# A change to a kernel

A Trainium2 kernel in raw Bass. Each change is traced through the code before it is run; then its result is given, and at the end why.

## The kernel

This version passes the check below. Parts that the changes do not touch are left out, as marked.

~~~python
from contextlib import ExitStack
from collections import namedtuple
import concourse.bass as bass
from concourse import mybir
ALU = mybir.AluOpType
ACT = mybir.ActivationFunctionType
AX = mybir.AxisListType
F32 = mybir.dt.float32
F16 = mybir.dt.float16
BF16 = mybir.dt.bfloat16
IMAGES, C, H, W = 8, 128, 64, 64
WIN = 8
TOK = WIN * WIN
HEADS = 8
DH = C // HEADS
STRIPS = H // WIN
SW = WIN * W
PAIRS = SW // (2 * TOK)
# ... lines 19 to 24 left out
DF = 512
FB = DF // C
# ... lines 27 to 33 left out
PER = STRIPS // 2
Unit = namedtuple("Unit", "kind half par no pairs body crosses image i")
def attention_conv(nc, x, wq, wk, wv, wf, bias_rows, gains, shifts, b1, w1, w2, convw, bn, consts, out):
    with ExitStack() as ctx:
        def sb(name, shape, dt=F32):
            return ctx.enter_context(nc.sbuf_tensor(name, shape, dt))
        def bank(name):
            return ctx.enter_context(nc.psum_tensor(name, [128, 512], F32))
        def sem(name):
            return ctx.enter_context(nc.semaphore(name))
        self_out = nc.dram_tensor("self_out", (IMAGES * STRIPS, C, SW), F32, kind="Internal").ap()
        ffn_out = nc.dram_tensor("ffn_out", (IMAGES, C, H * W), F32, kind="Internal").ap()
        wq_sb, wk_sb, wv_sb, wf_sb = (sb(n, [128, 2, C]) for n in ("wq_sb", "wk_sb", "wv_sb", "wf_sb"))
        w1_sb = sb("w1_sb", [128, DF])
        w2_sb = sb("w2_sb", [128, FB, C])
# ... lines 49 to 53 left out
        ident = sb("ident", [128, 128])
# ... lines 55 to 57 left out
        ones2 = sb("ones2", [2, 128], F16)
        brow_f = sb("brow_f", [1, 3 * C])
        brow_hi = sb("brow_hi", [1, 3 * C], F16)
        brow_lo = sb("brow_lo", [1, 3 * C], F16)
        brow = sb("brow", [2, 3, PAIRS, C], F16)
        half_neg = sb("half_neg", [128, PAIRS])
        eps = sb("eps", [128, PAIRS])
        xself = sb("xself", [128, 2, SW])
        xcross = sb("xcross", [128, 2, SW])
        xpatch = sb("xpatch", [128, 2, SW])
# ... lines 68 to 74 left out
        vb = sb("vb", [128, 2, PAIRS * 4, VC])
        negmax = sb("negmax", [128, 2, 8], BF16)
        negmax_b = sb("negmax_b", [128, 2, 8, TOK], BF16)
        prob = sb("prob", [128, 2, 512])
        rden = sb("rden", [128, 2, 4, 2])
        onorm = sb("onorm", [128, 2, PAIRS, C])
        oT = sb("oT", [128, SW])
        stats = sb("stats", [128, PAIRS, 6])
        mv = sb("mv", [128, PAIRS, 2])
# ... lines 84 to 89 stand in the diff
        low_out = sb("low_out", [128, LT])
        kvpad = sb("kvpad", [128, KP, KP])
        xf = sb("xf", [128, SW])
        hid = sb("hid", [128, FB, SW])
        x2 = sb("x2", [128, 2, SW])
        smap = sb("smap", [128, MAP, MAP], BF16)
        yconv = sb("yconv", [128, IMAGES * H * W], F16)
        ystats = sb("ystats", [128, IMAGES * STRIPS, 6])
# ... lines 98 to 106 stand in the diff
        s_xcross = [sem("s_xcross0"), sem("s_xcross1")]
        s_self_stored = [sem("s_self_stored0"), sem("s_self_stored1")]
        s_x2_stored = [sem("s_x2_stored0"), sem("s_x2_stored1")]
# ... lines 110 to 115 left out
        s_rstd = sem("s_rstd")
        s_rstd2 = sem("s_rstd2")
# ... lines 118 to 121 left out
        s_qhi = sem("s_qhi")
        s_qm_hi = sem("s_qm_hi")
        s_qm_lo = sem("s_qm_lo")
# ... lines 125 to 131 stand in the diff
        s_aggr = sem("s_aggr")
        s_gather = sem("s_gather")
        s_xn = sem("s_xn")
        s_xt = sem("s_xt")
        s_xt_out = sem("s_xt_out")
        s_max = sem("s_max")
        s_neg = sem("s_neg")
# ... lines 139 to 144 stand in the diff
        s_hid = sem("s_hid")
        s_relu = sem("s_relu")
        s_y2 = sem("s_y2")
        s_stats2 = sem("s_stats2")
        s_mv2 = sem("s_mv2")
        s_var2 = sem("s_var2")
        s_xn2 = sem("s_xn2")
        s_xt2 = sem("s_xt2")
        s_x2 = sem("s_x2")
        s_sign = sem("s_sign")
# ... lines 155 to 168 left out
        def pair_at(units, n):
            for u in units:
                if u is None or n < u.pairs:
                    return None if u is None else (u, n)
                n -= u.pairs
        def head(do, u, low):
            if low is not None and u.kind == "cross":
                do("apply", low)
                do("spread", low)
                do("pad_low", low)
                low = None
            do("gather", u)
# ... lines 181 to 210 stand in the diff
                    if unit_of is not None:
                        for stage in tables[unit_of.kind][distance].get(k, ((), (), ()))[place]:
                            if stage != "conv":
                                do(stage, unit_of)
                            elif not narrow and not (type(unit_of.i) is int and unit_of.i + unit_of.half == 0):
                                do("conv", unit_of, unit_of.i * 2 + (unit_of.half - 1))
                            elif narrow and unit_of.half == 1:
                                do("conv", unit_of, unit_of.i)
            for k in range(u.pairs):
                nxt = pair_at((u, after), k + 1)
                over = pair_at((u, after), k + 2)
                ends(k, 0)
                if nxt:
                    do("scores", *nxt)
                if over:
                    do("rough", *over)
# ... lines 227 to 237 stand in the diff
            def body(i):
                units = units_at(i)
                earlier = units_at(i - 1)[-2:] if not (type(i) is int and i == 0) else [None, None]
                later = units_at(i + 1)[0] if not (type(i) is int and i == PER - 1) else None
# ... lines 242 to 246 left out
            with fori(0, PER - 2) as i:
                body(i + 1)
            body(PER - 1)
            return units_at(PER - 1)[-2:]
        def finish(do, older, last, low):
            if last.kind == "self":
                for stage in ("turn", "project", "apply", "spread", "pool"):
                    do(stage, last)
# ... lines 255 to 268 stand in the diff
                return
# ... lines 270 to 283 stand in the diff
            do("scores", low, 0)
            do("rough", low, 1)
            end()
            do("scores", low, 1)
            end()
            do("weigh", low, 0)
            end()
            do("weigh", low, 1)
            if last.kind == "cross":
# ... lines 293 to 298 stand in the diff
            if last.kind == "cross":
                do("conv", last, STRIPS - 1)
        def walk(fori, do):
            per_image = 2 * STRIPS + 1
            older, last = strips_of_image(do, fori, None, lambda i: [
                unit("self", h, h, i * 2 + h, i, 0, 0, i) for h in range(2)])
            low = unit("low", 0, 0, STRIPS, 0, 0, 0, 0)
            finish(do, older, last, low)
            with fori(0, IMAGES - 1) as n:
                def pairs_of_units(i):
                    no = n * per_image + (i * 4 + (STRIPS + 1))
                    bc = n * PER + i
                    return [unit("self" if u % 2 == 0 else "cross", u // 2, u % 2, no + u,
                                 bc + PER if u % 2 == 0 else bc, bc * 2 + u // 2, n, i) for u in range(4)]
                low = unit("low", 0, 0, n * per_image + STRIPS, n, n * STRIPS, n, 0)
                older, last = strips_of_image(do, fori, low, pairs_of_units)
                finish(do, older, last, unit("low", 0, 0, n * per_image + (3 * STRIPS + 1), n + 1,
                                             n * STRIPS + STRIPS, n, 0))
            low = unit("low", 0, 0, (IMAGES - 1) * per_image + STRIPS, IMAGES - 1, (IMAGES - 1) * STRIPS,
                       IMAGES - 1, 0)
            older, last = strips_of_image(do, fori, low, lambda i: [
                unit("cross", h, h, i * 2 + (h + STRIPS + 1 + (IMAGES - 1) * per_image), i + (IMAGES - 1) * PER,
                     (i + (IMAGES - 1) * PER) * 2 + h, IMAGES - 1, i) for h in range(2)])
            finish(do, older, last, None)
        def convolved(u):
            if type(u.image) is int:
                return u.image * STRIPS + (2 * PER - 2 if type(u.i) is int and u.i * 2 + u.half == STRIPS - 1 else u.i)
            if type(u.i) is int and u.i == 0:
                return u.image * STRIPS
            return u.image * STRIPS + (u.i * 2 + (u.half - 1))
        def telling(stages):
            return lambda stage, *what: stages[stage](*what) if stage in stages else None
        def loads_after(u):
            if u.kind == "low" or (type(u.no) is int and u.no < 2):
                return None
            narrow = type(u.image) is int
            if type(u.i) is int and u.i == 0:
                return u.no - (1 if narrow else 2)
            return u.no - (1 if narrow else 3)
        def step(u):
            return PAIRS // u.pairs
        def pair_no(u, k):
            return u.no * PAIRS + k * step(u)
        def query_source(u):
            return xlow[:, :] if u.kind == "low" else (xself if u.kind == "self" else xcross)[:, u.half, :]
        def key_source(u):
            return xpatch[:, u.half, :] if u.kind == "cross" else query_source(u)
        def which(u):
            return 1 if u.kind == "cross" else 0
        block = ctx.enter_context(nc.Block())
        setup_loads = []
        for m in range(2):
            setup_loads += [(wq_sb[:, m, :], wq[m]), (wk_sb[:, m, :], wk[m]), (wv_sb[:, m, :], wv[m])]
            setup_loads += [(wf_sb[64 * h2:64 * h2 + 64, m, :], wf[m][h2]) for h2 in range(2)]
        setup_loads += [
            (w1_sb[:, :], w1), (w2_sb[:, :, :], w2.rearrange("(b f) n -> f b n", b=FB)), (b1_sb[:, :], b1),
            (gain[:, :], gains), (shift[:, :], shifts), (bn_sb[:, :], bn), (ident[:, :], consts[:, 0:128]),
            (headmask[:, :], consts[:, 128:132]), (half_neg[:, :], consts[:, 132:136]),
            (eps[:, :], consts[:, 264:268]),
            (ones2_f[:, :], consts[0:2, 136:264]), (brow_f[:, :], bias_rows),
            (hid[:, 0:3, :].rearrange("p a b -> p (a b)")[:, 0:TAPS * C], convw)]
        @block.sync
        def _(sp):
            for to, src in setup_loads:
                sp.dma_start(to, src).then_inc(s_setup, 16)
            sp.wait_ge(s_prep_v, 2)
            for r in range(PAIRS):
                for part, src in ((0, brow_hi), (1, brow_lo)):
                    sp.dma_start(brow[part:part + 1, :, r, :],
                                 src[:, :].rearrange("p (a c) -> p a c", a=3)).then_inc(s_brow, 16)
# ... lines 369 to 375 stand in the diff
                if u.kind == "cross":
                    sp.wait_ge(s_self_stored[u.half], u.body * 16 + 16)
                    sp.dma_start(xcross[:, u.half, :], self_out[strip, :, :].rearrange("a c t -> (a c) t")
                                 ).then_inc(s_xcross[u.half], 16)
            walk(nc.sync.Fori, telling({"queries": load_tokens}))
            for h in range(2):
                sp.wait_ge(s_x2_stored[h], 16 * IMAGES * PER)
            def chunk(dram, image, q):
                return dram[bass.ds(image, 1), :, q * CHUNK:(q + 1) * CHUNK].rearrange("a c t -> (a c) t")
            def load(image, q):
                sp.wait_ge(s_last_out[q], image * 16)
                sp.dma_start(lastx[:, q, :], chunk(ffn_out, image, q)).then_inc(s_last_in[q], 16)
            def store(image, q):
                sp.wait_ge(s_sum, image * CHUNKS + q + 1)
                sp.dma_start(chunk(out, image, q), lastx[:, q, :]).then_inc(s_last_out[q], 16)
            for q in range(CHUNKS):
                load(0, q)
            with nc.sync.Fori(0, IMAGES - 1) as i:
# ... lines 394 to 400 left out
            for q in range(CHUNKS):
                sp.wait_ge(s_last_out[q], 16 * IMAGES)
        @block.tensor
        def _(pe):
            mm = nc.tensor.matmul
            def project(u, kind):
                w = (wq_sb if kind == "q" else wk_sb)[:, which(u), :]
                src = (query_source(u) if kind == "q" else key_source(u)).rearrange(
# ... lines 409 to 414 left out
                last.then_inc(s_q if kind == "q" else s_k, 1)
            def project_q(u):
                if u.kind == "self":
                    pe.wait_ge(s_xself_in[u.half], u.body * 16 + 16)
                elif u.kind == "cross":
# ... lines 420 to 422 left out
                pe.wait_ge(s_proj_free, u.no * 3)
                project(u, "q")
            def project_k(u):
                if u.kind == "cross":
                    pe.wait_ge(s_xpatch, u.body * 2 + (u.half + 1))
                pe.wait_ge(s_proj_free, u.no * 3 + 1)
                project(u, "k")
            def project_v(u):
                pe.wait_ge(s_proj_free, u.no * 3 + 2)
                src = key_source(u)
                for p in range(u.pairs):
                    last = mm(ps_proj[:, C * p:C * p + C], src[:, C * p:C * p + C], wv_sb[:, which(u), :],
                              start=True, stop=True, skip_group_check=True)
                last.then_inc(s_v, 1)
            def rough_scores(u, k):
                if k == 0:
                    pe.wait_ge(s_qm_hi, u.no + 1)
                    pe.wait_ge(s_khi, u.no + 1)
                for j in range(4):
                    a = (j // 2) * u.pairs + k
                    last = mm(ps_max[:, 128 * j:128 * j + 128],
                              qm_hi[:, u.par, a, 2 * (j % 2):2 * (j % 2) + 2, :].rearrange("p h t -> p (h t)"),
                              ks_hi[:, u.par, a, :, :].rearrange("p w t -> p (w t)"),
# ... lines 446 to 452 stand in the diff
                for g in range(2):
                    a = g * u.pairs + k
                    for n, (kk, qq) in enumerate(((ks_hi, qm_hi), (ks_hi, qm_lo), (ks_lo, qm_hi))):
                        mm(ps[:, 256 * g:256 * g + 256], kk[:, u.par, a, :, :].rearrange("p w t -> p (w t)"),
                           qq[:, u.par, a, :, :].rearrange("p h t -> p (h t)"),
                           start=(g == 0 and n == 0), stop=False, skip_group_check=True)
                pe.wait_ge(s_negb, pair_no(u, k) + step(u))
                for j in range(4):
                    last = mm(ps[:, 128 * j:128 * j + 128],
                              negmax_b[:, k % 2, 2 * j:2 * j + 2, :].rearrange("p w t -> p (w t)"),
                              identb[:, :], start=False, stop=True, skip_group_check=True)
                last.then_inc(s_s, step(u))
            def weigh(u, k):
                if k == 0:
                    pe.wait_ge(s_proj_free, u.no * 3 + 3)
                pe.wait_ge(s_prob, pair_no(u, k) + step(u))
                pe.wait_ge(s_on, pair_no(u, k))
                for j in range(4):
                    last = mm(ps_o[:, VC * j:VC * j + VC], prob[:, k % 2, 128 * j:128 * j + 128],
                              vb[:, u.par, 4 * k + j, :], start=True, stop=True, skip_group_check=True)
                last.then_inc(s_pv, step(u))
# ... lines 474 to 506 stand in the diff
                    pe.wait_ge(s_yconv, convolved(u))
                pe.wait_ge(s_relu, u.crosses * FB + b)
                if b < FB:
# ... lines 510 to 525 stand in the diff
                pe.wait_ge(s_yconv, u.image * STRIPS + strip)
                for t in range(TAPS):
                    dy, dx = t // 3, t % 3
                    last = mm(ps_hid[:, :].rearrange("p (r w) -> p r w", r=WIN), convs[:, t, :],
                              smap[:, bass.ds(strip * WIN + dy, WIN), dx:dx + W],
                              start=(t == 0), stop=(t == TAPS - 1), skip_group_check=True)
                last.then_inc(s_conv, 1)
            pe.wait_ge(s_setup, 16 * len(setup_loads))
            pe.wait_ge(s_brow, 16 * 2 * PAIRS)
            pe.wait_ge(s_prep_v, 3)
            pe.wait_ge(s_prep_a, 1)
# ... lines 537 to 543 stand in the diff
                "out": turn_out, "conv": conv}))
        @block.scalar
        def _(act):
            activation = nc.scalar.activation
            def take_q(u):
# ... lines 549 to 554 stand in the diff
                                      qc_hi[:, 0:a * TOK].rearrange("p (a t) -> p a t", a=a), ACT.Identity,
                                      scale=headmask[:, h:h + 1])
                last.then_inc(s_qm_hi, 1)
            def take_k(u):
                act.wait_ge(s_k, u.no + 1)
                a = 2 * u.pairs
                for win in range(2):
                    r = slice(64 * win, 64 * win + 64)
                    last = activation(ks_hi[r, u.par, 0:a, win, :],
                                      ps_proj[r, 0:a * TOK].rearrange("p (a t) -> p a t", a=a), ACT.Identity)
                last.then_inc(s_khi, 1)
            def take_v(u):
                act.wait_ge(s_v, u.no + 1)
                a = 4 * u.pairs
                for win in range(2):
                    r = slice(64 * win, 64 * win + 64)
                    last = activation(vb[r, u.par, 0:a, 32 * win:32 * win + 32],
                                      ps_proj[r, 0:a * 32].rearrange("p (a t) -> p a t", a=a), ACT.Identity)
# ... lines 573 to 579 stand in the diff
                src = ps_t[:, 0:n].rearrange("p (a h t) -> p a h t", h=2, t=TOK)
                to = oT[:, 0:n].rearrange("p (a w t) -> p a w t", w=2, t=TOK)
                for win in range(2):
                    for h2 in range(2):
                        last = activation(to[64 * h2:64 * h2 + 64, :, win, :], src[64 * win:64 * win + 64, :, h2, :],
                                          ACT.Identity)
                last.then_inc(s_oT, 1)
            def take_output(u):
                act.wait_ge(s_xt, u.no + 1)
                if u.kind == "self":
                    act.wait_ge(s_self_stored[u.half], u.body * 16)
                    act.wait_ge(s_colsum, u.body * 2 + u.half)
                    to = xa[:, u.half, :]
                elif u.kind == "cross":
                    to = xf[:, :]
                else:
                    act.wait_ge(s_kv0, u.body)
                    to = low_out[:, :]
                m = which(u)
                activation(to, ps_t[:, 0:u.pairs * C], ACT.Identity, bias=shift[:, m:m + 1],
                           scale=gain[:, m:m + 1]).then_inc(s_xt_out, 1)
            def store_self(u):
                act.wait_ge(s_xt_out, u.no + 1)
                act.dma_start(self_out[bass.ds(u.body * 2 + u.half, 1), :, :].rearrange("a c t -> (a c) t"),
                              xa[:, u.half, :]).then_inc(s_self_stored[u.half], 16)
            def take_hidden(u, b):
                act.wait_ge(s_hid, u.crosses * FB + b + 1)
                activation(hid[:, b, :], ps_hid[:, :], ACT.Relu, bias=b1_sb[:, b:b + 1]).then_inc(s_relu, 1)
            def take_out(u):
                act.wait_ge(s_xt2, u.crosses + 1)
                act.wait_ge(s_x2_stored[u.half], u.body * 16)
                src = ps_t[:, :].rearrange("p (v r w) -> p v r w", v=WIN, r=WIN)
                activation(x2[:, u.half, :].rearrange("p (r v w) -> p v r w", r=WIN, v=WIN), src, ACT.Identity,
                           bias=shift[:, 2:3], scale=gain[:, 2:3]).then_inc(s_x2, 1)
                act.wait_ge(s_conv, u.image * STRIPS)
                rows = smap[:, bass.ds(u.i * 2 * WIN + (u.half * WIN + 1), WIN), 1:1 + W]
                activation(rows.rearrange("p r (v w) -> p v r w", v=WIN), src, ACT.Sign,
                           bias=shift[:, 2:3], scale=gain[:, 2:3]).then_inc(s_sign, 1)
                act.wait_ge(s_x2, u.crosses + 1)
                act.dma_start(ffn_out[bass.ds(u.image, 1), :, bass.ds(u.i * 2 * SW + u.half * SW, SW)
                                      ].rearrange("a c t -> (a c) t"),
                              x2[:, u.half, :]).then_inc(s_x2_stored[u.half], 16)
            def take_conv(u, strip):
                act.wait_ge(s_conv, u.image * STRIPS + (strip + 1))
                activation(yconv[:, bass.ds(u.image * H * W + strip * SW, SW)], ps_hid[:, :], ACT.Identity
                           ).then_inc(s_yconv, 1)
            act.wait_ge(s_setup, 16 * len(setup_loads))
            activation(convs[:, :, :].rearrange("p a b -> p (a b)"),
                       hid[:, 0:3, :].rearrange("p a b -> p (a b)")[:, 0:TAPS * C], ACT.Sign).then_inc(s_prep_a, 1)
            act.wait_ge(s_prep_v, 3)
# ... lines 630 to 636 stand in the diff
                "conv": take_conv}))
            act.wait_ge(s_bnab, 3)
            with nc.scalar.Fori(0, IMAGES) as i:
                for q in range(CHUNKS):
                    act.wait_ge(s_sum, i * CHUNKS + (q - 1) if q else i * CHUNKS)
                    activation(lasty[:, q % 2, :], yconv[:, bass.ds(i * H * W + q * CHUNK, CHUNK)], ACT.Identity,
                               bias=bnv[:, 6:7], scale=bnv[:, 4:5]).then_inc(s_affine, 1)
        @block.vector
        def _(dve):
            v = nc.vector
            def split_q(u):
                dve.wait_ge(s_qhi, u.no + 1)
                a = 2 * u.pairs
# ... lines 650 to 655 stand in the diff
                                           qc_lo[:, 0:a * TOK].rearrange("p (a t) -> p a t", a=a),
                                           headmask[:, h:h + 1], None, ALU.mult)
                last.then_inc(s_qm_lo, 1)
            def split_k(u):
                dve.wait_ge(s_khi, u.no + 1)
                a = 2 * u.pairs
                for win in range(2):
                    r = slice(64 * win, 64 * win + 64)
                    last = v.tensor_tensor(ks_lo[r, u.par, 0:a, win, :],
                                           ps_proj[r, 0:a * TOK].rearrange("p (a t) -> p a t", a=a),
                                           ks_hi[r, u.par, 0:a, win, :], ALU.subtract)
                last.then_inc(s_proj_free, 1)
            def maxima(u, k):
                dve.wait_ge(s_max, pair_no(u, k) + step(u))
                v.tensor_reduce(negmax[:, k % 2, :], ps_max[:, :].rearrange("p (a t) -> p a t", t=TOK), AX.X,
                                ALU.max, negate=True).then_inc(s_neg, step(u))
                dve.wait_ge(s_neg, pair_no(u, k) + step(u))
                v.tensor_copy(negmax_b[:, k % 2, :, :],
                              negmax[:, k % 2, :].unsqueeze(2).to_broadcast([128, 8, TOK])
                              ).then_inc(s_negb, step(u))
            def normalise(u, k):
                dve.wait_ge(s_pv, pair_no(u, k) + step(u))
                blocks = ps_o[:, 0:4 * VC].rearrange("p (j c) -> p j c", j=4)
                v.reciprocal(rden[:, k % 2, :, :], blocks[:, :, 64:66]).then_inc(s_rden, step(u))
                dve.wait_ge(s_rden, pair_no(u, k) + step(u))
                for h2 in range(2):
                    r = slice(64 * h2, 64 * h2 + 64)
                    last = v.tensor_tensor(
                        onorm[r, u.par, k, :].rearrange("p (w j d) -> p j w d", w=2, j=4),
# ... lines 685 to 714 stand in the diff
                dve.wait_ge(s_pooled, strip)
                v.tensor_reduce(colsum[:, :], xa[:, u.half, :].rearrange("p (a f) -> p a f", f=DOWN), AX.X,
                                ALU.add).then_inc(s_colsum, 1)
                dve.wait_ge(s_colsum, strip + 1)
                v.tensor_reduce(low_sum[:, bass.ds(u.i * 2 + u.half, 1), :].rearrange("p a (w c) -> p (a w) c", c=2),
                                colsum[:, :].rearrange("p (w r c) -> p w c r", r=DOWN, c=2), AX.X,
                                ALU.add).then_inc(s_pooled, 1)
            def make_low(low):
                dve.wait_ge(s_pooled, low.body * STRIPS + STRIPS)
                q = LH // WIN
                for wi in range(q):
                    last = v.tensor_scalar(
                        xlow[:, :].rearrange("p (a b s t) -> p a b s t", a=q, b=q, s=4)[:, wi, :, :, :],
                        low_sum[:, 4 * wi:4 * wi + 4, :].rearrange("p s (b t) -> p b s t", b=q),
                        1.0 / (DOWN * DOWN), None, ALU.mult)
                last.then_inc(s_xlow, 1)
            def pad_low(low):
                dve.wait_ge(s_xt_out, low.no + 1)
                dve.wait_ge(s_xpatch, low.body * STRIPS)
                q = LH // WIN
                for wi in range(q):
                    for wj in range(q):
                        src = low_out[:, :].rearrange("p (a s v r c) -> p a s v r c", a=q * q, s=4, v=4, r=2)
                        for r in range(2):
                            rows = kvpad[:, WIN * wi:WIN * wi + WIN, WIN * wj:WIN * wj + WIN]
                            last = v.tensor_copy(
                                rows.rearrange("p (s r) (v c) -> p s r v c", r=2, c=2)[:, :, r, :, :],
                                src[:, q * wi + wj, :, :, r, :])
# ... lines 743 to 747 left out
            def conv_stats(u, strip):
                dve.wait_ge(s_yconv, u.image * STRIPS + (strip + 1))
                v.bn_stats(ystats[:, bass.ds(u.image * STRIPS + strip, 1), :].rearrange("p a b -> p (a b)"),
                           yconv[:, bass.ds(u.image * H * W + strip * SW, SW)]).then_inc(s_ystats, 1)
# ... lines 752 to 754 left out
            v.tensor_tensor(brow_lo[:, :], brow_f[:, :], brow_hi[:, :], ALU.subtract).then_inc(s_prep_v, 1)
            v.tensor_copy(ones2[:, :], ones2_f[:, :])
            v.tensor_copy(identb[:, :], ident[:, :])
            v.memset(ks_hi[:, :, :, :, :], 0.0)
            v.memset(ks_lo[:, :, :, :, :], 0.0).then_inc(s_prep_v, 1)
# ... lines 760 to 767 stand in the diff
            dve.wait_ge(s_bnr, 2)
            v.tensor_tensor(bnv[:, 4:5], bnv[:, 3:4], bn_sb[:, 0:1], ALU.mult).then_inc(s_bnab, 1)
            dve.wait_ge(s_bnab, 1)
            v.tensor_tensor(bnv[:, 5:6], bnv[:, 0:1], bnv[:, 4:5], ALU.mult).then_inc(s_bnab, 1)
            dve.wait_ge(s_bnab, 2)
            v.tensor_tensor(bnv[:, 6:7], bn_sb[:, 1:2], bnv[:, 5:6], ALU.subtract).then_inc(s_bnab, 1)
            with nc.vector.Fori(0, IMAGES) as i:
                for q in range(CHUNKS):
                    dve.wait_ge(s_last_in[q], i * 16 + 16)
                    dve.wait_ge(s_affine, i * CHUNKS + q + 1)
                    v.tensor_tensor(lastx[:, q, :], lastx[:, q, :], lasty[:, q % 2, :], ALU.add).then_inc(s_sum, 1)
# ... lines 779 to 799 stand in the diff
                    last = g.tensor_copy(
                        xpatch[:, u.half, TOK * win:TOK * win + TOK].rearrange("p (r c) -> p r c", r=WIN),
# ... lines 802 to 805 left out
            g.memset(vb[:, :, :, :], 0.0).then_inc(s_prep_g, 1)
            pool.wait_ge(s_prep_g, 1)
# ... lines 808 to 814 stand in the diff
            g.tensor_tensor(bnv[:, 3:4], bnv[:, 2:3], half_neg[:, 0:1], ALU.pow).then_inc(s_bnr, 1)
def kernel(**inputs):
# ... lines 817 to 821 left out
    both = lambda name: np.stack([L0["sa_" + name], L0["ca_" + name]])
# ... lines 823 to 830 left out
    arrays = {
        "x": a["x"].reshape(IMAGES, C, STRIPS, WIN, W // WIN, WIN).transpose(0, 2, 1, 4, 3, 5
                                                                             ).reshape(IMAGES * STRIPS, C, SW),
        "wq": both("wq"), "wk": both("wk"), "wv": both("wv"),
        "wf": both("wf").reshape(2, HEADS // 2, 2, DH, C).transpose(0, 2, 1, 3, 4).reshape(2, 2, C // 2, C),
        "bias_rows": np.stack([L0["sa_bf"], L0["ca_bf"], L0["ffn_b2"]]).reshape(1, 3 * C),
        "gains": np.stack([L0["ln_self_g"], L0["ln_cross_g"], L0["ln_out_g"]], axis=1),
        "shifts": np.stack([L0["ln_self_b"], L0["ln_cross_b"], L0["ln_out_b"]], axis=1),
        "b1": L0["ffn_b1"].reshape(FB, C).T,
        "w1": L0["ffn_w1"], "w2": L0["ffn_w2"],
        "convw": a["L1_conv_weight"].transpose(1, 2, 3, 0).reshape(C, TAPS * C),
# ... lines 842 to 854 left out
~~~

## The check

Each version is built for the chip and then run in the instruction-level simulator with its race detector on. The run must end, and the outputs must be finite and agree with the reference within bounds. A version can fail by a data race, a semaphore race, a deadlock, NaN or inf, wrong values, a read of memory that it has not written, or a refusal by the build. The simulator fills memory that was never written with NaN and refuses most reads of bytes that still belong to an earlier tile. The race detector takes semaphore waits and drains, with what follows from them, as order. Queue order serves between TensorE's matmuls and transposes, except in the row-tile case below; on another engine it does not order a compute instruction's write after an earlier compute instruction's read, whatever the distance. It also counts as data races, when nothing orders them, two engines on one PSUM bank and 32-partition quadrant, reads included; two matmuls from different row tiles of one tiling mode into one bank and quadrant; and two Pool instructions in which different Q7 cores both read or both write the same 16 partitions, the cores being counted from each operand's start partition. A wait on an engine's compute instruction covers its earlier compute instructions. Most reads of SBUF or PSUM bytes last written under another tensor's name are refused, padding included.

## Change 1, to the kernel above

~~~diff
--- before.py
+++ after.py
@@ -84,6 +84,11 @@
         vareps = sb("vareps", [128, PAIRS])
         rstd = sb("rstd", [128, PAIRS])
         xn = sb("xn", [128, SW])
+        stats2 = sb("stats2", [128, PAIRS, 6])
+        mv2 = sb("mv2", [128, PAIRS, 2])
+        vareps2 = sb("vareps2", [128, PAIRS])
+        rstd2 = sb("rstd2", [128, PAIRS])
+        xn2 = sb("xn2", [128, SW])
         xa = sb("xa", [128, 2, SW])
         colsum = sb("colsum", [128, SW // DOWN])
         low_sum = sb("low_sum", [128, STRIPS, 32])
@@ -98,9 +103,8 @@
         bnv = sb("bnv", [128, 8])
         lastx = sb("lastx", [128, CHUNKS, CHUNK])
         lasty = sb("lasty", [128, 2, CHUNK])
-        ps_proj, ps_hid, ps_max, ps_o, ps_t, ps_y = (
-            bank(n) for n in ("ps_proj", "ps_hid", "ps_max", "ps_o", "ps_t", "ps_y"))
-        ps_s = [bank("ps_s0"), bank("ps_s1")]
+        ps_proj, ps_hid, ps_max, ps_s, ps_o, ps_t, ps_y, ps_y2 = (
+            bank(n) for n in ("ps_proj", "ps_hid", "ps_max", "ps_s", "ps_o", "ps_t", "ps_y", "ps_y2"))
         s_setup = sem("s_setup")
         s_brow = sem("s_brow")
         s_xself_in = [sem("s_xself_in0"), sem("s_xself_in1")]
@@ -125,7 +129,7 @@
         s_khi = sem("s_khi")
         s_ot = sem("s_ot")
         s_oT = sem("s_oT")
-        s_y = sem("s_y")
+        s_resid = sem("s_resid")
         s_stats = sem("s_stats")
         s_mv = sem("s_mv")
         s_var = sem("s_var")
@@ -139,6 +143,7 @@
         s_negb = sem("s_negb")
         s_s = sem("s_s")
         s_prob = sem("s_prob")
+        s_y = sem("s_y")
         s_pv = sem("s_pv")
         s_rden = sem("s_rden")
         s_on = sem("s_on")
@@ -181,30 +186,36 @@
             do("queries", u)
             if low is not None:
                 do("apply", low)
+            do("masks_hi", u)
             do("keys", u)
             if low is not None:
                 do("spread", low)
+            do("masks_lo", u)
             do("values", u)
+            do("take_values", u)
             if low is not None:
                 do("pad_low", low)
             do("rough", u, 0)
             do("scores", u, 0)
             do("rough", u, 1)
         ends_mixed = {
+            "cross": ({0: ((), ("turn", "residual"), ("project",)), 1: (("apply",), (), ("spread",)),
+                       2: ((), ("hidden0",), ("hidden1",)), 3: ((), ("hidden2",), ("hidden3",))},
+                      {0: ((), ("hidden4",), ()), 1: (("apply2",), (), ("out",)), 3: ((), ("conv",), ())}),
+            "self": ({2: ((), ("turn", "residual"), ("project",)), 3: (("apply",), (), ("spread",))},
+                     {0: ((), (), ("pool",))})}
+        ends_narrow = {
             "cross": ({0: ((), ("turn",), ("project",)), 1: (("apply",), (), ("spread",)),
                        2: ((), ("hidden0",), ("hidden1",)), 3: ((), ("hidden2",), ("hidden3",))},
-                      {0: ((), ("hidden4",), ()), 1: (("apply2",), (), ("out",)), 3: ((), ("conv",), ())}),
-            "self": ({2: ((), ("turn",), ("project",)), 3: (("apply",), (), ("spread",))},
-                     {0: ((), (), ("pool",))})}
-        ends_narrow = {
-            "cross": ({0: ((), ("turn",), ("project",)), 1: (("apply",), (), ("spread",)), 2: ((), ("hidden0",), ()),
-                       3: ((), ("hidden1", "hidden2"), ("hidden3", "hidden4"))},
-                      {0: (("apply2",), ("out",), ()), 1: ((), ("conv",), ())}),
+                      {0: ((), ("hidden4",), ()), 1: (("apply2",), ("out",), ()), 2: ((), ("conv",), ())}),
             "self": ({0: ((), ("turn",), ("project",)), 1: (("apply",), (), ("spread",)), 2: ((), ("pool",), ())},
                      {})}
+        starts_mixed = {0: (("queries",), ("masks_hi",)), 1: (("keys",), ("masks_lo",)),
+                        2: (("values",), ("take_values",))}
+        starts_narrow = {0: ((), ("queries", "masks_hi")), 1: (("keys",), ("masks_lo",)),
+                         2: (("values",), ("take_values",))}
         def run_unit(do, u, older, before, after, narrow):
-            starts = {1: ("queries", "keys"), 2: ("values",)} if narrow else {
-                0: ("queries",), 1: ("keys",), 2: ("values",)}
+            starts = starts_narrow if narrow else starts_mixed
             tables = ends_narrow if narrow else ends_mixed
             def ends(k, place):
                 for unit_of, distance in ((older, 1), (before, 0)):
@@ -227,11 +238,16 @@
                 if after and k == 0:
                     do("gather", after)
                 if after:
-                    for stage in starts.get(k, ()):
+                    for stage in starts.get(k, ((), ()))[0]:
                         do(stage, after)
                 ends(k, 1)
                 do("weigh", u, k)
                 ends(k, 2)
+                if after:
+                    for stage in starts.get(k, ((), ()))[1]:
+                        do(stage, after)
+                if narrow and k == u.pairs - 1:
+                    do("residual", u)
         def unit(kind, half, par, no, body, crosses, image, i):
             return Unit(kind, half, par, no, LPAIRS if kind == "low" else PAIRS, body, crosses, image, i)
         def strips_of_image(do, fori, low, units_at):
@@ -255,14 +271,21 @@
                 ends = []
             elif low is not None:
                 do("pool", older)
-                ends = ["turn", "project", "apply", "spread", "hidden0", "hidden1", "hidden2", "hidden3", "hidden4"]
+                do("turn", last)
+                ends = ["project", "apply", "spread", "hidden0", "hidden1", "hidden2", "hidden3", "hidden4"]
+                do("residual", last)
             else:
-                for stage in ("apply2", "out"):
-                    do(stage, older)
-                for strip, stage in enumerate(("turn", "project", "apply"), PER - 1):
-                    do(stage, last)
-                    do("conv", older, strip)
-                for stage in ("spread", "hidden0", "hidden1", "hidden2", "hidden3", "hidden4", "apply2", "out"):
+                do("turn", last)
+                do("hidden4", older)
+                do("project", last)
+                do("apply2", older)
+                do("conv", older, PER - 1)
+                do("out", older)
+                do("apply", last)
+                do("conv", older, PER)
+                do("spread", last)
+                do("conv", older, PER + 1)
+                for stage in ("hidden0", "hidden1", "hidden2", "hidden3", "hidden4", "apply2", "out"):
                     do(stage, last)
                 for strip in range(2 * PER - 2, STRIPS):
                     do("conv", last, strip)
@@ -270,14 +293,16 @@
             def end():
                 if ends:
                     do(ends.pop(0), last)
-            end()
             do("make_low", low)
             do("queries", low)
+            do("masks_hi", low)
             end()
             end()
             do("keys", low)
+            do("masks_lo", low)
             end()
             do("values", low)
+            do("take_values", low)
             end()
             do("rough", low, 0)
             end()
@@ -293,6 +318,7 @@
                 do("apply2", last)
                 do("out", last)
             do("turn", low)
+            do("residual", low)
             if last.kind == "cross":
                 do("conv", last, STRIPS - 2)
             do("project", low)
@@ -369,7 +395,7 @@
             def load_tokens(u):
                 strip = bass.ds(u.body * 2 + u.half, 1)
                 if loads_after(u) is not None:
-                    sp.wait_ge(s_y, loads_after(u))
+                    sp.wait_ge(s_resid, loads_after(u))
                 if u.kind == "self":
                     sp.dma_start(xself[:, u.half, :], x[strip, :, :].rearrange("a c t -> (a c) t")
                                  ).then_inc(s_xself_in[u.half], 16)
@@ -446,7 +472,8 @@
                               start=True, stop=True, skip_group_check=True)
                 last.then_inc(s_max, step(u))
             def scores(u, k):
-                ps = ps_s[k % 2]
+                ps = ps_s
+                pe.wait_ge(s_prob, pair_no(u, k))
                 if k == 0:
                     pe.wait_ge(s_qm_lo, u.no + 1)
                     pe.wait_ge(s_proj_free, u.no * 3 + 2)
@@ -474,33 +501,35 @@
             def turn_heads(u):
                 pe.wait_ge(s_on, u.no * PAIRS + PAIRS)
                 pe.wait_ge(s_xt_out, u.no)
-                pe.wait_ge(s_sign, u.crosses)
+                pe.wait_ge(s_sign, u.crosses - 1 if u.kind == "cross" and type(u.image) is int else u.crosses)
                 for p in range(u.pairs):
                     last = mm(ps_t[:, C * p:C * p + C], onorm[:, u.par, p, :], ident[:, :], is_transpose=True,
                               start=True, stop=True, skip_group_check=True)
                 last.then_inc(s_ot, 1)
-                residual(u, query_source(u), which(u))
-            def residual(u, src, bias):
-                for p in range(u.pairs):
-                    mm(ps_y[:, C * p:C * p + C], src[:, C * p:C * p + C], ident[:, :], is_transpose=True,
+            def residual(ps, pairs, src, bias):
+                for p in range(pairs):
+                    mm(ps[:, C * p:C * p + C], src[:, C * p:C * p + C], ident[:, :], is_transpose=True,
                        start=(p == 0), stop=False, skip_group_check=True)
-                mm(ps_y[:, 0:C * u.pairs], ones2[:, :],
-                   brow[:, bias, 0:u.pairs, :].rearrange("p a c -> p (a c)"), start=False, stop=False,
-                   skip_group_check=True)
+                return mm(ps[:, 0:C * pairs], ones2[:, :],
+                          brow[:, bias, 0:pairs, :].rearrange("p a c -> p (a c)"), start=False, stop=False,
+                          skip_group_check=True)
+            def attention_residual(u):
+                pe.wait_ge(s_xn, pair_no(u, 0))
+                residual(ps_y, u.pairs, query_source(u), which(u)).then_inc(s_resid, 1)
             def project_out(u):
                 pe.wait_ge(s_oT, u.no + 1)
                 for p in range(u.pairs):
-                    last = mm(ps_y[:, C * p:C * p + C], oT[:, C * p:C * p + C], wf_sb[:, which(u), :],
-                              start=False, stop=True, skip_group_check=True)
-                last.then_inc(s_y, 1)
-            def turn_tokens(pairs, done):
+                    mm(ps_y[:, C * p:C * p + C], oT[:, C * p:C * p + C], wf_sb[:, which(u), :],
+                       start=False, stop=True, skip_group_check=True).then_inc(s_y, step(u))
+            def turn_tokens(src, pairs, normalised, count_at, done):
                 for p in range(pairs):
-                    last = mm(ps_t[:, C * p:C * p + C], xn[:, C * p:C * p + C], ident[:, :], is_transpose=True,
+                    pe.wait_ge(normalised, count_at(p))
+                    last = mm(ps_t[:, C * p:C * p + C], src[:, C * p:C * p + C], ident[:, :], is_transpose=True,
                               start=True, stop=True, skip_group_check=True)
                 last.then_inc(done, 1)
             def spread(u):
-                pe.wait_ge(s_xn, u.no + 1)
-                turn_tokens(u.pairs, s_xt)
+                pe.wait_ge(s_sign, u.crosses)
+                turn_tokens(xn, u.pairs, s_xn, lambda p: pair_no(u, p) + step(u), s_xt)
             def hidden(u, b):
                 if b == 0:
                     pe.wait_ge(s_xt_out, u.no + 1)
@@ -510,16 +539,16 @@
                     mm(ps_hid[:, :], w1_sb[:, C * b:C * b + C], xf[:, :], start=True, stop=True,
                        skip_group_check=True).then_inc(s_hid, 1)
                 if b == 0:
-                    residual(u, xf, 2)
+                    pe.wait_ge(s_xn2, u.crosses * PAIRS)
+                    residual(ps_y2, PAIRS, xf, 2)
                 else:
                     for p in range(PAIRS):
-                        last = mm(ps_y[:, C * p:C * p + C], hid[:, b - 1, C * p:C * p + C], w2_sb[:, b - 1, :],
+                        last = mm(ps_y2[:, C * p:C * p + C], hid[:, b - 1, C * p:C * p + C], w2_sb[:, b - 1, :],
                                   start=False, stop=(b == FB), skip_group_check=True)
-                if b == FB:
-                    last.then_inc(s_y2, 1)
+                        if b == FB:
+                            last.then_inc(s_y2, 1)
             def turn_out(u):
-                pe.wait_ge(s_xn2, u.crosses + 1)
-                turn_tokens(PAIRS, s_xt2)
+                turn_tokens(xn2, PAIRS, s_xn2, lambda p: u.crosses * PAIRS + p + 1, s_xt2)
             def conv(u, strip):
                 pe.wait_ge(s_sign, u.image * STRIPS + (strip + (1 if type(strip) is int and strip == STRIPS - 1 else 2)))
                 pe.wait_ge(s_relu, u.crosses * FB + FB)
@@ -537,7 +566,8 @@
             pe.wait_ge(s_prep_g, 2)
             walk(nc.tensor.Fori, telling({
                 "queries": project_q, "keys": project_k, "values": project_v, "rough": rough_scores,
-                "scores": scores, "weigh": weigh, "turn": turn_heads, "project": project_out, "spread": spread,
+                "scores": scores, "weigh": weigh, "turn": turn_heads, "residual": attention_residual,
+                "project": project_out, "spread": spread,
                 "hidden0": lambda u: hidden(u, 0), "hidden1": lambda u: hidden(u, 1),
                 "hidden2": lambda u: hidden(u, 2), "hidden3": lambda u: hidden(u, 3),
                 "hidden4": lambda u: hidden(u, 4),
@@ -549,6 +579,8 @@
                 act.wait_ge(s_q, u.no + 1)
                 a = 2 * u.pairs
                 activation(qc_hi[:, 0:a * TOK], ps_proj[:, 0:a * TOK], ACT.Identity, scale=QS).then_inc(s_qhi, 1)
+            def mask_q_hi(u):
+                a = 2 * u.pairs
                 act.wait_ge(s_qhi, u.no + 1)
                 for h in range(4):
                     last = activation(qm_hi[:, u.par, 0:a, h, :],
@@ -573,7 +605,7 @@
                 last.then_inc(s_proj_free, 1)
             def exponentials(u, k):
                 act.wait_ge(s_s, pair_no(u, k) + step(u))
-                activation(prob[:, k % 2, :], ps_s[k % 2][:, :], ACT.Exp).then_inc(s_prob, step(u))
+                activation(prob[:, k % 2, :], ps_s[:, :], ACT.Exp).then_inc(s_prob, step(u))
             def take_turned(u):
                 act.wait_ge(s_ot, u.no + 1)
                 n = u.pairs * C
@@ -630,7 +662,7 @@
             act.wait_ge(s_prep_g, 2)
             act.wait_ge(s_prep_a, 1)
             walk(nc.scalar.Fori, telling({
-                "queries": take_q, "keys": take_k, "values": take_v, "scores": exponentials, "turn": take_turned,
+                "queries": take_q, "masks_hi": mask_q_hi, "keys": take_k, "take_values": take_v, "scores": exponentials, "turn": take_turned,
                 "spread": take_output, "hidden0": lambda u: take_hidden(u, 0),
                 "hidden1": lambda u: take_hidden(u, 1), "hidden2": lambda u: take_hidden(u, 2),
                 "hidden3": lambda u: take_hidden(u, 3), "pool": store_self, "out": take_out,
@@ -650,6 +682,8 @@
                 v.scalar_tensor_tensor(out=qc_lo[:, 0:a * TOK], in0=ps_proj[:, 0:a * TOK], scalar=QS,
                                        in1=qc_hi[:, 0:a * TOK], op0=ALU.mult, op1=ALU.subtract
                                        ).then_inc(s_proj_free, 1)
+            def mask_q_lo(u):
+                a = 2 * u.pairs
                 dve.wait_ge(s_proj_free, u.no * 3 + 1)
                 for h in range(4):
                     last = v.tensor_scalar(qm_lo[:, u.par, 0:a, h, :],
@@ -685,30 +719,30 @@
                         blocks[r, :, 0:64].rearrange("p j (w h d) -> p j w h d", w=2, h=2)[:, :, :, h2, :],
                         rden[r, k % 2, :, :].unsqueeze(3).to_broadcast([64, 4, 2, DH]), ALU.mult)
                 last.then_inc(s_on, step(u))
-            def norm_stats(pairs, count, done, stats_done, mv_done):
-                dve.wait_ge(done, count)
+            def norm_stats(ps, to, mean_var, pairs, done, count_at, count, stats_done, mv_done):
                 for p in range(pairs):
-                    last = v.bn_stats(stats[:, p, :], ps_y[:, C * p:C * p + C])
+                    dve.wait_ge(done, count_at(p))
+                    last = v.bn_stats(to[:, p, :], ps[:, C * p:C * p + C])
                 last.then_inc(stats_done, 1)
                 dve.wait_ge(stats_done, count)
                 dve.sem_inc(s_aggr, 1)
                 for p in range(pairs):
-                    last = v.bn_aggr(mv[:, p, :], stats[:, p, :])
+                    last = v.bn_aggr(mean_var[:, p, :], to[:, p, :])
                 last.then_inc(mv_done, 1)
-            def norm_apply(pairs, count, rstd_done, done):
+            def norm_apply(ps, to, mean_var, factor, pairs, count, rstd_done, done, by):
                 dve.wait_ge(rstd_done, count)
                 for p in range(pairs):
-                    last = v.tensor_scalar(xn[:, C * p:C * p + C], ps_y[:, C * p:C * p + C], mv[:, p, 0:1],
-                                           rstd[:, p:p + 1], ALU.subtract, ALU.mult)
-                last.then_inc(done, 1)
-            def stats1(u):
-                norm_stats(u.pairs, u.no + 1, s_y, s_stats, s_mv)
-            def apply1(u):
-                norm_apply(u.pairs, u.no + 1, s_rstd, s_xn)
-            def stats2(u):
-                norm_stats(PAIRS, u.crosses + 1, s_y2, s_stats2, s_mv2)
-            def apply2(u):
-                norm_apply(PAIRS, u.crosses + 1, s_rstd2, s_xn2)
+                    v.tensor_scalar(to[:, C * p:C * p + C], ps[:, C * p:C * p + C], mean_var[:, p, 0:1],
+                                    factor[:, p:p + 1], ALU.subtract, ALU.mult).then_inc(done, by)
+            def stats_of(u):
+                norm_stats(ps_y, stats, mv, u.pairs, s_y, lambda p: pair_no(u, p) + step(u), u.no + 1, s_stats, s_mv)
+            def apply_to(u):
+                norm_apply(ps_y, xn, mv, rstd, u.pairs, u.no + 1, s_rstd, s_xn, step(u))
+            def stats2_of(u):
+                norm_stats(ps_y2, stats2, mv2, PAIRS, s_y2, lambda p: u.crosses * PAIRS + p + 1, u.crosses + 1,
+                           s_stats2, s_mv2)
+            def apply2_to(u):
+                norm_apply(ps_y2, xn2, mv2, rstd2, PAIRS, u.crosses + 1, s_rstd2, s_xn2, 1)
             def pool(u):
                 strip = u.body * 2 + u.half
                 dve.wait_ge(s_xt_out, u.no + 1)
@@ -760,8 +794,8 @@
             dve.wait_ge(s_prep_v, 3)
             dve.wait_ge(s_prep_g, 2)
             walk(nc.vector.Fori, telling({
-                "queries": split_q, "keys": split_k, "rough": maxima, "weigh": normalise, "project": stats1,
-                "apply": apply1, "hidden4": stats2, "apply2": apply2, "pool": pool, "make_low": make_low,
+                "queries": split_q, "masks_lo": mask_q_lo, "keys": split_k, "rough": maxima, "weigh": normalise, "project": stats_of,
+                "apply": apply_to, "hidden4": stats2_of, "apply2": apply2_to, "pool": pool, "make_low": make_low,
                 "pad_low": pad_low, "conv": conv_stats}))
             dve.wait_ge(s_ystats, IMAGES * STRIPS)
             v.bn_aggr(bnv[:, 0:2], ystats[:, :, :].rearrange("p a b -> p (a b)")).then_inc(s_bn, 1)
@@ -779,21 +813,22 @@
         @block.gpsimd
         def _(pool):
             g = nc.gpsimd
-            def inv_sqrt(pairs, count, mv_done, var_done, rstd_done):
+            def inv_sqrt(var, var_eps, to, pairs, count, mv_done, var_done, rstd_done):
                 pool.wait_ge(mv_done, count)
-                g.tensor_tensor(vareps[:, 0:pairs], mv[:, 0:pairs, 1], eps[:, 0:pairs], ALU.add).then_inc(var_done, 1)
+                g.tensor_tensor(var_eps[:, 0:pairs], var[:, 0:pairs, 1], eps[:, 0:pairs], ALU.add
+                                ).then_inc(var_done, 1)
                 pool.wait_ge(var_done, count)
-                g.tensor_tensor(rstd[:, 0:pairs], vareps[:, 0:pairs], half_neg[:, 0:pairs], ALU.pow
+                g.tensor_tensor(to[:, 0:pairs], var_eps[:, 0:pairs], half_neg[:, 0:pairs], ALU.pow
                                 ).then_inc(rstd_done, 1)
-            def rstd1(u):
-                inv_sqrt(u.pairs, u.no + 1, s_mv, s_var, s_rstd)
-            def rstd2(u):
-                inv_sqrt(PAIRS, u.crosses + 1, s_mv2, s_var2, s_rstd2)
+            def rstd_of(u):
+                inv_sqrt(mv, vareps, rstd, u.pairs, u.no + 1, s_mv, s_var, s_rstd)
+            def rstd2_of(u):
+                inv_sqrt(mv2, vareps2, rstd2, PAIRS, u.crosses + 1, s_mv2, s_var2, s_rstd2)
             def gather(u):
                 if u.kind != "cross":
                     return
                 pool.wait_ge(s_kv, u.image + 1)
-                pool.wait_ge(s_y, loads_after(u))
+                pool.wait_ge(s_resid, loads_after(u))
                 pool.sem_inc(s_gather, 1)
                 rows = kvpad[:, bass.ds(u.i * 2 * STRIDE + u.half * STRIDE, WIN), :]
                 for win in range(STRIPS):
@@ -808,7 +843,7 @@
             for win in range(2):
                 last = g.memset(vb[64 * win:64 * win + 64, :, :, 64 + win:65 + win], 1.0)
             last.then_inc(s_prep_g, 1)
-            walk(nc.gpsimd.Fori, telling({"gather": gather, "project": rstd1, "hidden4": rstd2}))
+            walk(nc.gpsimd.Fori, telling({"gather": gather, "project": rstd_of, "hidden4": rstd2_of}))
             pool.wait_ge(s_bn, 1)
             g.tensor_tensor(bnv[:, 2:3], bnv[:, 1:2], eps[:, 0:1], ALU.add).then_inc(s_bnr, 1)
             pool.wait_ge(s_bnr, 1)
~~~

### Trace

1. Hunks in order.
- New SBUF tensors `stats2`, `mv2`, `vareps2`, `rstd2`, `xn2` for the second norm.
- PSUM: the two `ps_s` banks become one; `ps_y2` is added. Eight banks before and after.
- `s_resid` is new; `s_y` is declared later.
- `head`, `ends_*`, `starts_*`, `run_unit`, `finish`: new stages "masks_hi", "masks_lo", "take_values", "residual"; the stages are reordered.
- SP `load_tokens` and Pool `gather` wait on `s_resid` instead of `s_y`.
- `scores`: one bank, new `pe.wait_ge(s_prob, pair_no(u, k))`.
- `turn_heads`: the `s_sign` target is lowered for narrow cross units; the residual moves to `attention_residual`.
- `project_out`: `then_inc(s_y, step(u))` on every matmul into `ps_y`.
- `turn_tokens`: a wait per pair; `spread` waits on `s_sign`.
- `hidden`: uses `ps_y2`; `s_y2` is incremented per matmul at `b == FB`.
- ScalarE and VectorE mask functions are split out.
- `norm_stats` waits per pair; `norm_apply` increments per pair.
- Pool `inv_sqrt` takes its buffers as arguments.

2. Constants. `TOK = 64`, `SW = 512`, `PAIRS = 512 // 128 = 4`, `FB = 4`, `PER = 4`. For a strip unit `step(u) = 1` and `pair_no(u, k) = 4*u.no + k`. `bank` makes `[128, 512]` fp32, which is 2 KiB per partition, one whole bank per name. Names: proj, hid, max, s, o, t, y, y2, eight in all, equal to the eight banks. SBUF growth per partition: 96 + 32 + 16 + 16 + 2048 = 2208 bytes. The total cannot be formed because several shapes are left out.

3. Single `ps_s`. Can the scores of pair k overwrite the bank while ScalarE exponentiates pair k-1? `exponentials` increments `s_prob` by `step(u)` on the activation itself. For unit 0: k=0 waits for `s_prob >= 0`; k=1 waits for 1, given by the Exp of pair 0; k=3 waits for 3; unit 1, k=0 waits for 4, the Exp of pair 3 of unit 0. Each Exp waits for `s_s >= pair_no + step`, carried by the last matmul. The Trainium skill, page "TensorE: Matmul & The Clock Gate", states that matmuls start and end in program order, so that increment covers the earlier ones. ScalarE has only to reach the Exp of the previous pair, whose `s_s` TensorE has already issued, so no cycle forms. `pe.wait_ge(s_prob, pair_no(u, k))` closes it.

4. Startup order on TensorE, first image (narrow self units, `no` 0 to 7). `head` for unit 0: queries, keys, values, rough 0, scores 0, rough 1. ScalarE runs `take_q`, `mask_q_hi`, `take_k`, `take_v`. VectorE runs `split_q`, `split_k`, `mask_q_lo`, since "masks_lo" now follows "keys". `s_proj_free`: `split_q` gives 1, `project_k` waits for 1, `split_k` gives 2, `project_v` waits for 2, `take_v` gives 3. `mask_q_lo` waits for `u.no*3 + 1 = 1`, already met. `rough_scores` waits for `s_qm_hi >= 1` and `s_khi >= 1`, both produced by then. `scores` waits for `s_qm_lo >= 1`, produced after `split_k`. The start runs through.

5. `run_unit` for unit 0 (`before` and `older` are None). k=0: scores 1, rough 2, weigh 0, then queries and masks_hi for unit 1. k=1: keys, weigh 1, masks_lo. k=2: values, weigh 2, take_values. At k=2 `over` is `(after, 0)`, so rough of unit 1 pair 0 waits for `s_qm_hi >= 2` and `s_khi >= 2`, produced at k=0 and k=1. At k=3 scores of unit 1 pair 0 waits for `s_qm_lo >= 2` (k=1) and `s_proj_free >= 5`, from `split_k` of unit 1. After weigh 3, `narrow and k == u.pairs - 1` issues "residual" for unit 0: `pe.wait_ge(s_xn, 0)` passes, `ps_y` is written with `start=(p == 0)`, and `s_resid` becomes 1. No wait so far lacks a producer.

6. Unit 1, k=0, with `before` = unit 0 and `ends_narrow["self"]`: "turn" at place 1, "project" at place 2. `turn_heads` waits for `s_on >= 4`, `s_xt_out >= 0`, `s_sign >= 0`. `take_turned` increments `s_oT` to 1. Then `project_out` runs:
`mm(ps_y[:, C * p:C * p + C], oT[...], wf_sb[...], start=False, stop=True, ...).then_inc(s_y, step(u))` for p = 0..3, so `s_y` goes 1, 2, 3, 4. The four matmuls have no wait between them; the only wait is `s_oT` ahead of the loop.

7. The reader, `stats_of(u)`, for unit 0: `count_at = lambda p: pair_no(u, p) + step(u)` gives 1, 2, 3, 4. In `norm_stats`, p=0 does `dve.wait_ge(s_y, 1)` and then `v.bn_stats(to[:, 0, :], ps[:, 0:128])`. Is that read ordered against the later writes? It is ordered after matmul p=0 only. Matmuls p=1, 2, 3 write `ps_y[:, 128:256]`, `[:, 256:384]`, `[:, 384:512]`: the same bank, all 128 partitions, hence all four quadrants. Do earlier VectorE waits cover them? Ahead of `stats_of(unit 0)` VectorE has waited on `s_pv` for weigh 0 of unit 1 and on `s_max`, `s_qhi`; all of these come from instructions that precede `project_out` on TensorE or do not depend on it. No TensorE wait between those matmuls depends on the `bn_stats`. So `bn_stats` p=0 and matmuls p=1..3 are unordered in both directions. The Trainium skill, page "PSUM — Partial Sum Buffer", states that two engines on one bank and quadrant collide even at disjoint columns, and the check counts this as a data race. The old code waited once, on `last.then_inc(s_y, 1)` after all four matmuls. The fault follows from the waits alone and does not depend on timing.

8. Could anything stop the run between steps 5 and 7? The load for unit 2 waits for `s_resid >= loads_after = 2 - 3 = -1` or, narrow with `u.image` an int, on line order: `u.no - 1 = 1` in both branches. `s_resid` reaches 1 at the end of unit 0, and the queries of unit 2 come at unit 1, k=0, after "project" of unit 0. That residual is the last reader of `xself[:, 0, :]` for unit 0, so the reload is ordered. This is met in time and lies beside or after the access of step 7.

9. The same pattern in `hidden`: at `b == FB` each of four matmuls into `ps_y2` increments `s_y2`, and `stats2_of` waits for `u.crosses*4 + p + 1`. `bn_stats` on `ps_y2[:, 0:128]` is unordered against matmuls p=1..3. This second bank conflict first occurs with a cross unit, later than step 7.

10. `turn_tokens` per pair. `norm_apply` reads `ps_y` and writes `xn[:, 128p:...]` in SBUF, incrementing `s_xn`; TensorE waits for `4*no + p + 1`, reads that slice and writes `ps_t`. Different banks, disjoint SBUF bytes, so the split is sound there. `attention_residual` of unit 1 waits for `s_xn >= 4`, all four applies of unit 0, before it rewrites `ps_y`. `hidden` at b=0 waits for `s_xn2 >= u.crosses*4` likewise.

11. New names. `stats2`, `mv2` are written by VectorE, `vareps2`, `rstd2` by Pool from SBUF operands only, `xn2` by VectorE, each before its first read through `s_stats2`, `s_mv2`, `s_var2`, `s_rstd2`, `s_xn2`. The lowered `s_sign` target and the reordered `finish` act only in the last image, long after step 7.

12. Weighing. No build refusal appears in the printed lines, and the start traces without deadlock to the first "project" stage. There the VectorE `bn_stats` read of `ps_y` at `s_y >= 1` stands unordered against three TensorE writes to the same bank, on every schedule. The `ps_y2` conflict ranks second. The forecast is a data race, a PSUM bank conflict on `ps_y` in the first unit.

Verdict before the run: it fails with a data race (chance of passing: 3 in 100).

### Result

The version failed with a data race.

~~~text
PsumBankConflict: PSUM bank conflict (core 0): DVE READ(ps_y) and the earlier PE WRITE(ps_y) both use PSUM bank 6, partitions 0-31, and nothing orders them: the earlier instruction is PE instruction #145 and engine DVE is only synchronized with PE instructions through #142.
Prior Instruction I-659 :  PE Matmult out=[dt.float32@ps_y_set+384:[[512, 128], [1, 128]]] in=[dt.float32@wf_sb_set:[[256, 128], [1, 128]], dt.float32@oT_set+384:[[512, 128], [1, 128]]] start_tensor_calc=False stop_tensor_calc=True tile_size=(128, 128) tile_position=(0, 0)  update:S[s_y]++1
Current Instruction I-7287 : DVE BNStats wait:S[s_y]>=1 out=[dt.float32@stats_set:[[24, 128], [1, 6]]] in=[dt.float32@ps_y_set:[[512, 128], [1, 128]]] 
~~~

## Trying a fix

Steps 7 and 9 found this. Matmul #145 writes `ps_y` at column 384; the `bn_stats` at `s_y` >= 1 is synchronized only through PE #142. One wait in `norm_stats` for the last pair's count, before any read, covers `ps_y` and `ps_y2`.

~~~diff
--- before.py
+++ after.py
@@ -721,6 +721,6 @@
                 last.then_inc(s_on, step(u))
             def norm_stats(ps, to, mean_var, pairs, done, count_at, count, stats_done, mv_done):
+                dve.wait_ge(done, count_at(pairs - 1))
                 for p in range(pairs):
-                    dve.wait_ge(done, count_at(p))
                     last = v.bn_stats(to[:, p, :], ps[:, C * p:C * p + C])
                 last.then_inc(stats_done, 1)
~~~

The last count is `u.no * 4 + 4` for strip and low units and `u.crosses * 4 + 4` for the second norm. Both are reached by matmuls with no wait between them, so no cycle arises. `attention_residual` and `hidden` wait for all applies before the next write. What remains is a fault this one hid, in the reordered final stages, the lowered `s_sign` target or the single score bank; the printed waits there trace through, so a pass is more likely. Chance of passing: 80 in 100.

The patched version passed the check.

The pass confirms that one wait for the last pair's count orders the `bn_stats` reads behind the `ps_y` and `ps_y2` matmuls; the patched version was not run on a chip. The patch cures the fault. It gives up the overlap of early `bn_stats` with later matmuls; the increment per matmul stays. The `ps_y2` part was not tested alone. The forecast's count for low units rests on `LPAIRS`, a left-out line.

## Why change 1 failed

The rule is the checker's: two engines on one PSUM bank and 32-partition quadrant must be ordered. The Trainium skill, page "PSUM — Partial Sum Buffer", states that such a pair collides at disjoint columns too, raises `PSUM_COLLISION` and mostly gives the reader wrong data, so a chip would be harmed whenever the accesses overlap in time. Before the change, one `last.then_inc(s_y, 1)` and one wait ahead of the loop protected these lines.

The trace in hindsight. Step 7 decided it and named the reported pair. Step 9's `ps_y2` conflict was not run by itself; the patched version no longer has it.

Two details were false. Step 8, "lies beside or after the access of step 7": the stage order that the step gives is right, but on the SP queue, which runs the load, "queries" is the only stage, so the load is not placed after "project"; only `s_resid >= 1` orders it, so it may run earlier. The target -1 named in that step does not apply, because the unit is narrow and `loads_after` gives 1. Step 11, "the reordered `finish` act only in the last image": "masks_hi", "take_values" and `do("residual", low)` were added to the low-unit path, which runs from the first image on. Step 3 left the reuse of `prob[:, k % 2, :]` unchecked. Step 5 rested on left-out lines for `after` and `narrow`.

To carry over. When a single increment on the last matmul is split into one per matmul so that a VectorE or ScalarE reader can start early, check whether the remaining matmuls write the same PSUM bank and quadrant. Disjoint columns of one bank do not separate the two engines.
